# A change to a kernel

A Trainium2 kernel in raw Bass for eight cores. Each change is traced through the code before it is run; then its result is given, and at the end why.

## The inputs

From the reference program:

~~~python
kernel_name = 'mk_rec_standalone_d1_rec_r8_338394'
_drawn_inputs = setup_inputs
def setup_inputs(seed: int=0):
    np.random.seed(seed)
    _w = jnp.asarray
    def _rec_inputs():
        import jax
        import jax.numpy as jnp
        _rk = jax.random.key(seed)
        r_dense_features = -0.000520686 + 1.00062 * jax.random.normal(jax.random.fold_in(_rk, 1), (2048, 512), jnp.float32)
        r_sparse_features = jax.random.randint(jax.random.fold_in(_rk, 2), (26, 2048, 50), 0, 12500, jnp.int32)
        return (r_dense_features, r_sparse_features)
    r_dense_features, r_sparse_features = _rec_inputs()
    def _L0_rec_setup():
        import jax, jax.numpy as jnp
        import numpy as np
        NUM_TABLES = 26
        NUM_EMB = 12500
        EMB_DIM = 64
        DENSE_DIM = 512
        BATCH = 512
        BAG = 50
        HIDDEN_OUT = 512
        def _mlp(x, w1, b1, w2, b2):
            h = jax.nn.relu(x @ w1.T + b1)
            return jax.nn.relu(h @ w2.T + b2)
        key = jax.random.key(seed)
        ks = jax.random.split(key, 12)
        dense_features = jax.random.normal(ks[0], (BATCH, DENSE_DIM), dtype=jnp.float32)
        sparse_features = jax.random.randint(ks[1], (NUM_TABLES, BATCH, BAG), 0, NUM_EMB, dtype=jnp.int64)
        emb_tables = jax.random.normal(ks[2], (NUM_TABLES, NUM_EMB, EMB_DIM), dtype=jnp.float32) * 0.01
        d_w1 = jax.random.normal(ks[3], (DENSE_DIM, DENSE_DIM), dtype=jnp.float32) * (1.0 / np.sqrt(DENSE_DIM))
        d_b1 = jnp.zeros((DENSE_DIM,), dtype=jnp.float32)
        d_w2 = jax.random.normal(ks[4], (EMB_DIM, DENSE_DIM), dtype=jnp.float32) * (1.0 / np.sqrt(DENSE_DIM))
        d_b2 = jnp.zeros((EMB_DIM,), dtype=jnp.float32)
        feat_dim = EMB_DIM * NUM_TABLES + EMB_DIM
        o_w1 = jax.random.normal(ks[5], (HIDDEN_OUT, feat_dim), dtype=jnp.float32) * (1.0 / np.sqrt(feat_dim))
        o_b1 = jnp.zeros((HIDDEN_OUT,), dtype=jnp.float32)
        o_w2 = jax.random.normal(ks[6], (1, HIDDEN_OUT), dtype=jnp.float32) * (1.0 / np.sqrt(HIDDEN_OUT))
        o_b2 = jnp.zeros((1,), dtype=jnp.float32)
        return dict(dense_features=dense_features, sparse_features=sparse_features, emb_tables=emb_tables, d_w1=d_w1, d_b1=d_b1, d_w2=d_w2, d_b2=d_b2, o_w1=o_w1, o_b1=o_b1, o_w2=o_w2, o_b2=o_b2)
    _L0_rec_all = _L0_rec_setup()
    _L0_rec_in = {k: v for k, v in _L0_rec_all.items() if k in ('emb_tables', 'd_w1', 'd_b1', 'd_w2', 'd_b2', 'o_w1', 'o_b1', 'o_w2', 'o_b2')}
    del _L0_rec_all
    return {'r_dense_features': r_dense_features, 'r_sparse_features': r_sparse_features, 'L0_rec_emb_tables': _L0_rec_in['emb_tables'], 'L0_rec_d_w1': _L0_rec_in['d_w1'], 'L0_rec_d_b1': _L0_rec_in['d_b1'], 'L0_rec_d_w2': _L0_rec_in['d_w2'], 'L0_rec_d_b2': _L0_rec_in['d_b2'], 'L0_rec_o_w1': _L0_rec_in['o_w1'], 'L0_rec_o_b1': _L0_rec_in['o_b1'], 'L0_rec_o_w2': _L0_rec_in['o_w2'], 'L0_rec_o_b2': _L0_rec_in['o_b2']}
def setup_inputs(seed=0):
    import zlib
    import numpy as np
    out = dict(_drawn_inputs(seed))
    spreads = {'L0_rec_d_b1': (0.0, 0.1), 'L0_rec_d_b2': (0.0, 0.1), 'L0_rec_o_b1': (0.0, 0.1)}
    factors = {}
    for name, (base, spread) in spreads.items():
        noise = np.random.default_rng([zlib.crc32(name.encode()), seed]).standard_normal(out[name].shape)
        drawn = base * np.exp(spread * noise) if base else spread * noise
        out[name] = jnp.asarray(drawn.astype(out[name].dtype))
    for name, factor in factors.items():
        out[name] = (out[name] * factor).astype(out[name].dtype)
    return out
~~~

## The kernel

This version passes the check below.

~~~python
from contextlib import ExitStack
import numpy as np
import concourse.bass as bass
import concourse.mybir as mybir
P = 128
ALU = mybir.AluOpType
ACT = mybir.ActivationFunctionType
AXX = mybir.AxisListType.X
F32 = mybir.dt.float32
F32R = mybir.dt.float32r
BF16 = mybir.dt.bfloat16
U8 = mybir.dt.uint8
U16 = mybir.dt.uint16
I32 = mybir.dt.int32
CORES = 8
NT, NV, D = 26, 12500, 64
ROWS, BAG = 2048, 50
DI, HID = 512, 512
NB = ROWS // CORES
UNITS = NB // P
GATHERED = 3
NS = NT - GATHERED
LOW = -(-NV // P)
NVP = P * LOW
PLANES = 2
ROW_BLOCK = 7
ROW_BLOCKS = LOW // ROW_BLOCK
PIECE = 4 * ROW_BLOCK
PIECES = -(-LOW // PIECE)
SPLITS = PIECES - 1
PAIRS = NB // 2
HALF = 64
IDX_ROWS = HALF + BAG
K1 = IDX_ROWS + 1
ONES = float(np.uint32(0x3F803F80).view(np.float32))
SHIFTS = float(np.uint32(0x4B004B00).view(np.float32))
PAD = 1 << 14
SECOND = 256.0
CP = 8
CC = 2 * CP
CHUNKS = PAIRS // CP
IDX_TABLES = 2
STRIDE = 128
SLOTS = 2
ROUND_CHUNKS = 4
ROUND_PAIRS = ROUND_CHUNKS * CP
ROUNDS = CHUNKS // ROUND_CHUNKS
HOTS = 2
SCRATCH_BYTES = 8192
RING = 2
LATE = 1
ACT_LEAD = 4
DENSE_FIRST = 3
DENSE_LAST = DENSE_FIRST + 9
FIRST_HIDDEN = DENSE_LAST + 8
DENSE_PIECE = PIECES - 2
GATHERS = GATHERED * UNITS
GROUP = 5
GROUPS = BAG // GROUP
GROUP_RING = 6
ADDS = GROUPS - 1
TURN_STEP = 2
W_RING = 2
assert LOW == ROW_BLOCKS * ROW_BLOCK and NB % P == 0 and 2 * D == P \
    and LOW <= STRIDE and ROW_BLOCKS == CHUNKS - 2 and BAG % GROUP == 0
GATHERS = GATHERED * UNITS
IDX_LOADS = -(-NS // IDX_TABLES)
COUNTED_STEPS = NS * CHUNKS
STEPS = COUNTED_STEPS + LATE + ROW_BLOCKS + 1
def place(k):
    return (k + ROW_BLOCKS) % CHUNKS
def rows_of(m):
    first = m % PIECES * PIECE
    return first, min(PIECE, LOW - first)
def split_piece(s):
    return PIECES * (s // SPLITS) + s % SPLITS
def blocks_through(m):
    first, rows = rows_of(m)
    return ROW_BLOCKS * (m // PIECES) + (first + rows) // ROW_BLOCK
def piece_due(m):
    return CHUNKS * (m // PIECES + 1) + LATE + rows_of(m)[0] // ROW_BLOCK
def unit_step(g):
    return min(ROUND_CHUNKS * (add_round(ADDS * (g + 1) - 1) + 1), COUNTED_STEPS + ROW_BLOCKS // 2)
def add_round(n):
    group = GROUPS * (n // ADDS) + n % ADDS + 1
    return (8 * (group + 1) + 4) // 5
def schedule():
    features = {}
    for t in range(NS - 1):
        features["counted", t] = CHUNKS * (t + 2)
    features["counted", NS - 1] = STEPS - 1
    for g in range(GATHERS):
        features["gathered", g] = unit_step(g) + TURN_STEP + 4
    return features, sorted(features, key=features.get)
def build():
    nc = bass.Bass("TRN2", target_bir_lowering=False, dynamic_dma_scratch_size=SCRATCH_BYTES)
    def dram(name, shape, dt=F32, kind="ExternalInput"):
        return nc.dram_tensor(name, shape, dt, kind=kind).ap()
    tables = dram("tables", [NT, NVP, D])
    pair_idx = dram("pair_idx", [IDX_LOADS, IDX_ROWS, IDX_TABLES, PAIRS], I32)
    bag_idx_in = dram("bag_idx", [P, GATHERS * BAG], I32)
    dense_t = dram("dense_t", [DI, NB])
    dw1_t = dram("dw1_t", [DI, DI])
    dw2_t = dram("dw2_t", [DI, D])
    db1 = dram("db1", [P, DI // P])
    db2 = dram("db2", [D, 1])
    ow1_first = dram("ow1_first", [D + 1, HID])
    ow1_counted = dram("ow1_counted", [NS, P, HID])
    ow1_gathered = dram("ow1_gathered", [GATHERED * D, HID])
    ow2_in = dram("ow2", [P, HID])
    ob2_in = dram("ob2", [P, 1])
    out = dram("out", [NB, 1], kind="ExternalOutput")
    with ExitStack() as ctx:
        def sb(name, shape, dt):
            return ctx.enter_context(nc.sbuf_tensor(name, shape, dt))
        def sem(name):
            return ctx.enter_context(nc.semaphore(name))
        raw = sb("raw", [P, LOW, D], F32)
        planes = sb("planes", [P, RING, PIECE, PLANES, D], F32)
        counts = sb("counts", [P, CHUNKS, ROW_BLOCK, CHUNKS, CC], F32)
        hot_high = sb("hot_high", [P, HOTS, ROUND_PAIRS // 2, P, 2], BF16)
        hot_low = sb("hot_low", [P, HOTS, ROUND_PAIRS // 2, LOW, 2], BF16)
        idx = sb("idx", [P, IDX_TABLES, PAIRS], I32)
        high = sb("high", [P, 2, PAIRS], U16)
        low = sb("low", [P, 2, PAIRS], U16)
        iota = sb("iota", [P, P, 2], U16)
        ident = sb("ident", [P, P], F32)
        feat_t = sb("feat_t", [P, W_RING, NB], F32)
        w1 = sb("w1", [P, W_RING, HID], F32)
        w_ends = sb("w_ends", [P, HID], F32)
        bag_idx = sb("bag_idx_sb", [P, GATHERS * BAG], I32)
        rows_in = sb("rows_in", [P, GROUP_RING, GROUP * D], F32)
        bag_part = sb("bag_part", [P, GROUP * D], F32)
        base = bag_part[:, 0:GATHERS * BAG].bitcast(I32)
        dense_out = sb("dense_out", [D + 1, NB], F32)
        b1 = sb("b1", [P, DI // P], F32)
        b2 = sb("b2", [D, 1], F32)
        ob2 = sb("ob2_sb", [P, 1], F32)
        y = sb("y", [P, UNITS], F32)
        y_rows = sb("y_rows", [UNITS, P], F32)
        slots = ctx.enter_context(nc.psum_tensor("slots", [P, SLOTS, CP * STRIDE], F32))
        hidden = [ctx.enter_context(nc.psum_tensor(f"hidden{k}", [P, 512], F32)) for k in range(UNITS)]
        acc = ctx.enter_context(nc.psum_tensor("acc", [P, 512], F32))
        turned = ctx.enter_context(nc.psum_tensor("turned", [P, 512], F32))
        consts_set = sem("consts_set")
        iota_ready = sem("iota_ready")
        ident_ready = sem("ident_ready")
        tails_set = sem("tails_set")
        idx_loaded = sem("idx_loaded")
        digits_set = sem("digits_set")
        piece_loaded = [sem(f"piece_loaded{i}") for i in range(PIECES)]
        piece_rounded = sem("piece_rounded")
        piece_split = sem("piece_split")
        hots_set = sem("hots_set")
        weighted_second = sem("weighted_second")
        slot_filled = sem("slot_filled")
        slot_emptied = sem("slot_emptied")
        rows_summed = sem("rows_summed")
        sums_copied = sem("sums_copied")
        gathered_summed = sem("gathered_summed")
        gathered_copied = sem("gathered_copied")
        bag_idx_loaded = sem("bag_idx_loaded")
        base_set = sem("base_set")
        rows_ready = sem("rows_ready")
        group_landed = [sem(f"group_landed{i}") for i in range(GROUP_RING)]
        group_added = sem("group_added")
        dense_loaded = sem("dense_loaded")
        dense_product = sem("dense_product")
        dense_done = sem("dense_done")
        ones_set = sem("ones_set")
        w_loaded = [sem(f"w_loaded{i}") for i in range(W_RING)]
        first_w_loaded = sem("first_w_loaded")
        last_w_loaded = sem("last_w_loaded")
        first_hidden_added = sem("first_hidden_added")
        hidden_added = sem("hidden_added")
        hidden_ready = sem("hidden_ready")
        final_step = sem("final_step")
        y_turned = sem("y_turned")
        y_stored = sem("y_stored")
        x_t = w1[:, :, :].rearrange("p a o -> p (a o)").rearrange("p (b n) -> p b n", b=4)
        late_rows = raw[:, rows_of(DENSE_PIECE)[0]:, :].rearrange("p l d -> p (l d)")
        dw1 = [late_rows[:, b * DI:(b + 1) * DI] for b in range(4)]
        dw2 = late_rows[:, 4 * DI:4 * DI + 4 * D].rearrange("p (b o) -> p b o", b=4)
        dense_hid = [feat_t[:, 0, :], feat_t[:, 1, :], w_ends[:, 0:NB], w_ends[:, NB:2 * NB]]
        weighted = hot_high[:, :, :, :, :].rearrange("p a b c e -> p (a b c e)").bitcast(F32)[:, 0:UNITS * HID] \
            .rearrange("p (k o) -> p k o", k=UNITS)
        block = ctx.enter_context(nc.Block())
        PIECES_ALL = NS * PIECES
        features, order = schedule()
        place_of = {f: n for n, f in enumerate(order)}
        def stored(t, k):
            if t % 2 == 0:
                return counts[:, 0:ROW_BLOCKS, :, place(k), :]
            return counts[:, place(k), :, 0:ROW_BLOCKS, :].rearrange("p r a n -> p a r n")
        def counted_row(t, a, r):
            return counts[:, a, r, :, :] if t % 2 == 0 else counts[:, :, r, a, :]
        def feature_rows(f):
            return PLANES * D if f[0] == "counted" else D
        def hidden_step(f, k):
            if f[0] == "gathered":
                return features[f] if f[1] % UNITS == k else None
            return min(features[f] + k, STEPS - 1)
        gathered_bank = turned[0:D, 0:P]
        @block.sync
        def _(sp):
            def load_idx(i):
                if i >= 1:
                    sp.wait_ge(digits_set, 2 * IDX_TABLES * i)
                sp.dma_start(idx[0:IDX_ROWS, :, :], pair_idx[i]).then_inc(idx_loaded, 16)
            def load_piece(m):
                first, rows = rows_of(m)
                t, q = divmod(m, PIECES)
                if t >= 1 and q == SPLITS:
                    sp.wait_ge(rows_summed, ROW_BLOCKS * t)
                elif t >= 1:
                    sp.wait_ge(piece_split, SPLITS * (t - 1) + q + 1)
                elif q >= DENSE_PIECE:
                    sp.wait_ge(dense_product, 5)
                sp.dma_start(raw[:, first:first + rows, :],
                             tables[m // PIECES].rearrange("(p l) d -> p l d", l=LOW)[:, first:first + rows, :]) \
                  .then_inc(piece_loaded[q], 16)
            def load_weights(n):
                if n >= W_RING:
                    sp.wait_ge(hidden_added, n - W_RING + 1)
                else:
                    sp.wait_ge(dense_product, 4)
                kind, i = order[n]
                rows = feature_rows(order[n])
                src = ow1_counted[i] if kind == "counted" else ow1_gathered[D * (i // UNITS):D * (i // UNITS + 1), :]
                sp.dma_start(w1[0:rows, n % W_RING, :], src).then_inc(w_loaded[n % W_RING], 16)
            load_idx(0)
            sp.wait_ge(dense_loaded, 16 * 5)
            weights = 0
            for m in range(PIECES_ALL):
                t, q = divmod(m, PIECES)
                while weights < len(order) and t >= 1 and \
                        (weights < W_RING or features[order[weights - W_RING]] + 2 < piece_due(m - PIECES)):
                    load_weights(weights)
                    weights += 1
                load_piece(m)
                if q == 0 and t % IDX_TABLES == 0 and t // IDX_TABLES + 1 < IDX_LOADS:
                    load_idx(t // IDX_TABLES + 1)
                if m == DENSE_PIECE:
                    sp.dma_start(w_ends[0:D + 1, :], ow1_first).then_inc(first_w_loaded, 16)
                    sp.dma_start(ob2[:, :], ob2_in).then_inc(last_w_loaded, 16)
                if (t, q) == (2, 0):
                    sp.wait_ge(first_hidden_added, 1)
                    sp.dma_start(w_ends[:, :], ow2_in).then_inc(last_w_loaded, 16)
            for n in range(weights, len(order)):
                load_weights(n)
            sp.wait_ge(final_step, 2 * UNITS + 1)
            sp.dma_start(out.rearrange("(k p) a -> k (p a)", p=P), y_rows[:, :]).then_inc(y_stored, 16)
            sp.wait_ge(y_stored, 16)
        @block.gpsimd
        def _(pool):
            pool.iota(iota[:, :, :], pattern=[[1, P], [0, 2]], base=0, channel_multiplier=0).then_inc(iota_ready, 1)
            pool.dma_start(bag_idx[:, :], bag_idx_in).then_inc(bag_idx_loaded, 16)
            pool.wait_ge(iota_ready, 1)
            tails = hot_high[96:P, :, :, :, :].rearrange("p a b c e -> p a (b c e)").bitcast(F32)
            for i in range(HOTS):
                pool.memset(tails[:, i, :], ONES).then_inc(tails_set, 1)
                pool.wait_ge(tails_set, i + 1)
            pool.memset(dense_out[D:D + 1, :], 1.0).then_inc(ones_set, 1)
            pool.wait_ge(ones_set, 1)
            pool.memset(ident[:, :], 0.0).then_inc(consts_set, 1)
            pool.wait_ge(consts_set, 1)
            pool.affine_select(out=ident[:, :], in_=ident[:, :], compare_op=ALU.not_equal, fill=1.0,
                               base=0, pattern=[[-1, P]], channel_multiplier=1).then_inc(ident_ready, 1)
            pool.wait_ge(ident_ready, 1)
            pool.iota(base.rearrange("p (t n) -> p t n", t=GATHERED), pattern=[[NVP, GATHERED], [0, UNITS * BAG]],
                      base=NS * NVP, channel_multiplier=0).then_inc(base_set, 1)
            pool.wait_ge(base_set, 1)
            pool.wait_ge(bag_idx_loaded, 16)
            pool.tensor_tensor(bag_idx[:, :], bag_idx[:, :], base, ALU.add).then_inc(rows_ready, 1)
            pool.wait_ge(rows_ready, 1)
            all_rows = tables.rearrange("t v d -> (t v) d")
            for m in range(GATHERS * GROUPS):
                if m >= GROUP_RING:
                    g, k = divmod(m - GROUP_RING, GROUPS)
                    pool.wait_ge(group_added, ADDS * g + max(k, 1))
                for n in range(m * GROUP, (m + 1) * GROUP):
                    j = n % GROUP
                    pool.indirect_dma_start(rows_in[:, m % GROUP_RING, j * D:(j + 1) * D], None, all_rows,
                                            bass.IndirectOffsetOnAxis(ap=bag_idx[:, n:n + 1], axis=0)) \
                        .then_inc(group_landed[m % GROUP_RING], 16)
            for i in range(GROUP_RING):
                pool.wait_ge(group_landed[i], 16 * GROUP * len(range(i, GATHERS * GROUPS, GROUP_RING)))
        @block.tensor
        def _(pe):
            def count_chunk(step):
                r = step // ROUND_CHUNKS
                if step % ROUND_CHUNKS == 0:
                    pe.wait_ge(weighted_second, r + 1)
                if step >= SLOTS:
                    pe.wait_ge(slot_emptied, step - SLOTS + 1)
                for i in range(CP):
                    pair = CP * (step % ROUND_CHUNKS) + i
                    last = pe.matmul(slots[:, step % SLOTS, i * STRIDE:i * STRIDE + LOW],
                                     hot_high[0:K1, r % HOTS, pair // 2, :, pair % 2],
                                     hot_low[0:K1, r % HOTS, pair // 2, :, pair % 2], start=True, stop=True)
                last.then_inc(slot_filled, 1)
            def sum_rows(t, a):
                if a == 0 and t == NS - 1:
                    pe.wait_ge(slot_emptied, CHUNKS * (t + 1))
                if a == 0 and t >= 1:
                    pe.wait_ge(sums_copied, t)
                q, first = divmod(a * ROW_BLOCK, PIECE)
                m = PIECES * t + q
                split = SPLITS * t + q
                if first == 0 and q < SPLITS:
                    pe.wait_ge(piece_split, split + 1)
                elif first == 0:
                    pe.wait_ge(piece_loaded[q], 16 * (t + 1))
                for r in range(ROW_BLOCK):
                    row = a * ROW_BLOCK + r
                    if q < SPLITS:
                        mm = pe.matmul(acc[:, 0:NB], planes[:, split % RING, first + r, :, :].rearrange("p s d -> p (s d)").bitcast(F32R),
                                       counted_row(t, a, r).bitcast(F32R), start=(row == 0), stop=False)
                    else:
                        half = row % 2
                        mm = pe.matmul(acc[half * D:(half + 1) * D, 0:NB], raw[:, row, :], counted_row(t, a, r),
                                       start=False, stop=(row >= LOW - 2))
                mm.then_inc(rows_summed, 1)
            def dense_product_of(o, b):
                if o == 0 and b == 0:
                    pe.wait_ge(dense_loaded, 16 * 5)
                if o >= 2 and b == 0:
                    pe.wait_ge(dense_done, o - 1 if o < 4 else 4)
                if o < 4:
                    mm = pe.matmul(hidden[o % 2][:, 0:NB], dw1[b][:, o * P:(o + 1) * P], x_t[:, b, :],
                                   start=(b == 0), stop=(b == 3))
                else:
                    mm = pe.matmul(hidden[0][0:D, 0:NB], dw2[:, b, :], dense_hid[b], start=(b == 0), stop=(b == 3))
                if b == 3:
                    mm.then_inc(dense_product, 1)
            def turn_gathered(g):
                if g == 0:
                    pe.wait_ge(ident_ready, 1)
                pe.wait_ge(group_added, ADDS * (g + 1))
                if g > 0:
                    pe.wait_ge(gathered_copied, g)
                for j in range(GROUP):
                    mm = pe.matmul(gathered_bank, bag_part[:, j * D:(j + 1) * D], ident[:, :],
                                   start=(j == 0), stop=(j == GROUP - 1))
                mm.then_inc(gathered_summed, 1)
            def add_hidden(f, k):
                n = place_of[f]
                rows = feature_rows(f)
                cols = slice(k * P, (k + 1) * P) if f[0] == "counted" else slice(0, P)
                if k == 0 or f[0] == "gathered":
                    pe.wait_ge(w_loaded[n % W_RING], 16 * (n // W_RING + 1))
                    if f[0] == "counted":
                        pe.wait_ge(sums_copied, f[1] + 1)
                    else:
                        pe.wait_ge(gathered_copied, f[1] + 1)
                mm = pe.matmul(hidden[k][:, :], feat_t[0:rows, n % W_RING, cols], w1[0:rows, n % W_RING, :],
                               start=False, stop=(n == len(order) - 1))
                if n == len(order) - 1:
                    mm.then_inc(hidden_ready, 1)
                elif k == UNITS - 1 or f[0] == "gathered":
                    mm.then_inc(hidden_added, 1)
            def first_hidden():
                pe.wait_ge(first_w_loaded, 16)
                pe.wait_ge(ones_set, 1)
                pe.wait_ge(dense_done, 5)
                for k in range(UNITS):
                    mm = pe.matmul(hidden[k][:, :], dense_out[:, k * P:(k + 1) * P], w_ends[0:D + 1, :], start=True, stop=False)
                mm.then_inc(first_hidden_added, 1)
            def turn_y():
                pe.wait_ge(final_step, 2 * UNITS)
                pe.matmul(turned[0:UNITS, 0:P], y[:, :], ident[:, :], start=True, stop=True).then_inc(y_turned, 1)
            for step in range(STEPS):
                if step < COUNTED_STEPS:
                    count_chunk(step)
                for b in range(4):
                    if DENSE_FIRST <= step - b // 2 < DENSE_FIRST + 8 and (step - b // 2 - DENSE_FIRST) % 2 == 0:
                        dense_product_of((step - b // 2 - DENSE_FIRST) // 2, b)
                    if step == DENSE_LAST + b // 2:
                        dense_product_of(4, b)
                if step == FIRST_HIDDEN:
                    first_hidden()
                t, a = divmod(step - LATE, CHUNKS)
                if t >= 1 and a < ROW_BLOCKS:
                    sum_rows(t - 1, a)
                for g in range(GATHERS):
                    if step == unit_step(g) + TURN_STEP:
                        turn_gathered(g)
                for f in order:
                    for k in range(UNITS):
                        if hidden_step(f, k) == step:
                            add_hidden(f, k)
            turn_y()
        @block.scalar
        def _(act):
            act.dma_start(x_t[:, :, :], dense_t.rearrange("(b p) n -> p b n", p=P)).then_inc(dense_loaded, 16)
            act.dma_start(late_rows[:, 0:4 * DI].rearrange("p (b o) -> p b o", b=4),
                          dw1_t.rearrange("(b p) o -> p b o", p=P)).then_inc(dense_loaded, 16)
            act.dma_start(dw2[:, :, :], dw2_t.rearrange("(b p) o -> p b o", p=P)).then_inc(dense_loaded, 16)
            act.dma_start(b1[:, :], db1).then_inc(dense_loaded, 16)
            act.dma_start(b2[:, :], db2).then_inc(dense_loaded, 16)
            act.wait_ge(iota_ready, 1)
            act.activation(y[:, 0:1], iota[:, 0:1, 0], ACT.Copy)
            def dense_layer(o):
                act.wait_ge(dense_product, o + 1)
                if o < 4:
                    dst, src, bias = dense_hid[o], hidden[o % 2][:, 0:NB], b1[:, o:o + 1]
                else:
                    dst, src, bias = dense_out[0:D, :], hidden[0][0:D, 0:NB], b2[:, 0:1]
                act.activation(dst, src, ACT.Relu, bias=bias).then_inc(dense_done, 1)
            def round_piece(n):
                m = split_piece(n)
                first, rows = rows_of(m)
                act.wait_ge(piece_loaded[m % PIECES], 16 * (m // PIECES + 1))
                if n >= RING:
                    act.wait_ge(rows_summed, blocks_through(split_piece(n - RING)))
                act.activation(planes[:, n % RING, 0:rows, 0, :].bitcast(F32R), raw[:, first:first + rows, :], ACT.Copy) \
                    .then_inc(piece_rounded, 1)
            def features_free(f):
                if place_of[f] >= W_RING:
                    act.wait_ge(hidden_added, place_of[f] - W_RING + 1)
            def copy_sums(t):
                act.wait_ge(rows_summed, ROW_BLOCKS * (t + 1))
                features_free(("counted", t))
                act.activation(feat_t[:, place_of["counted", t] % W_RING, :], acc[:, 0:NB], ACT.Copy) \
                    .then_inc(sums_copied, 1)
            def copy_gathered(g):
                act.wait_ge(gathered_summed, g + 1)
                features_free(("gathered", g))
                act.activation(feat_t[0:D, place_of["gathered", g] % W_RING, 0:P], gathered_bank, ACT.Copy) \
                    .then_inc(gathered_copied, 1)
            def take_counts(step):
                t, k = divmod(step, CHUNKS)
                assert place(k) >= ROW_BLOCKS or LATE + place(k) < k
                act.wait_ge(slot_filled, step + 1)
                src = slots[:, step % SLOTS, :].bitcast(U8).rearrange("p (i l s) -> p l i s", i=CP, s=4)[:, 0:LOW, :, 0:2] \
                    .rearrange("p (a r) i s -> p a r i s", r=ROW_BLOCK)
                act.activation(stored(t, k).bitcast(F32R).rearrange("p a r (i s) -> p a r i s", s=2), src, ACT.Copy) \
                    .then_inc(slot_emptied, 1)
            pieces = 0
            for i in range(COUNTED_STEPS):
                while pieces < NS * SPLITS and piece_due(split_piece(pieces)) <= i + ACT_LEAD:
                    round_piece(pieces)
                    pieces += 1
                take_counts(i)
                for o in range(5):
                    if i == (DENSE_FIRST + 2 * o if o < 4 else DENSE_LAST) + 2:
                        dense_layer(o)
                if i % CHUNKS == LATE + ROW_BLOCKS and i >= CHUNKS:
                    copy_sums(i // CHUNKS - 1)
                for g in range(GATHERS):
                    if i == unit_step(g) + TURN_STEP + 2:
                        copy_gathered(g)
            for n in range(pieces, NS * SPLITS):
                round_piece(n)
            copy_gathered(GATHERS - 1)
            copy_sums(NS - 1)
        @block.vector
        def _(dve):
            rows = slice(0, IDX_ROWS)
            def split_high(t):
                dve.wait_ge(idx_loaded, 16 * (t // IDX_TABLES + 1))
                dve.tensor_scalar(high[rows, t % 2, :], idx[rows, t % IDX_TABLES, :], 1.0 / LOW, -(LOW - 1) / (2 * LOW),
                                  ALU.mult, ALU.add).then_inc(digits_set, 1)
            def split_low(t):
                dve.wait_ge(digits_set, 2 * t + 1)
                dve.scalar_tensor_tensor(low[rows, t % 2, :], high[rows, t % 2, :], -float(LOW), idx[rows, t % IDX_TABLES, :],
                                         ALU.mult, ALU.add).then_inc(digits_set, 1)
            def compare(dst, size, digit, r):
                t, h = divmod(r, ROUNDS)
                shape = [IDX_ROWS, ROUND_PAIRS // 2, size, 2]
                a = iota[rows, 0:size, :].unsqueeze(1).to_broadcast(shape)
                b = digit[rows, t % 2, h * ROUND_PAIRS:(h + 1) * ROUND_PAIRS].rearrange("p (b e) -> p b e", e=2) \
                    .unsqueeze(2).to_broadcast(shape)
                return dve.tensor_tensor(dst, a, b, ALU.is_equal)
            def high_one_hots(r):
                if r % ROUNDS == 0:
                    dve.wait_ge(digits_set, 2 * (r // ROUNDS) + 1)
                compare(hot_high[rows, r % HOTS, :, :, :], P, high, r).then_inc(hots_set, 1)
            def low_one_hots(r):
                if r % ROUNDS == 0:
                    dve.wait_ge(digits_set, 2 * (r // ROUNDS) + 2)
                compare(hot_low[rows, r % HOTS, :, :, :], LOW, low, r).then_inc(hots_set, 1)
            def weight_second(r):
                second = hot_low[HALF:IDX_ROWS, r % HOTS, :, :, :].rearrange("p b l e -> p (b l e)")
                dve.wait_ge(hots_set, 2 * (r + 1))
                dve.tensor_scalar(second, second, SECOND, None, ALU.mult).then_inc(weighted_second, 1)
            def take_rest(n):
                m = split_piece(n)
                first, rows = rows_of(m)
                dve.wait_ge(piece_rounded, n + 1)
                dve.tensor_tensor(planes[:, n % RING, 0:rows, 1, :].bitcast(F32R), raw[:, first:first + rows, :],
                                  planes[:, n % RING, 0:rows, 0, :], ALU.subtract) \
                    .then_inc(piece_split, 1)
            def add_group(g, k):
                m = GROUPS * g + k
                if k == 1:
                    dve.wait_ge(group_landed[(m - 1) % GROUP_RING], 16 * GROUP * ((m - 1) // GROUP_RING + 1))
                    if g > 0:
                        dve.wait_ge(gathered_summed, g)
                else:
                    dve.wait_ge(group_added, ADDS * g + k - 1)
                dve.wait_ge(group_landed[m % GROUP_RING], 16 * GROUP * (m // GROUP_RING + 1))
                before = rows_in[:, (m - 1) % GROUP_RING, :] if k == 1 else bag_part[:, :]
                dve.tensor_tensor(bag_part[:, :], before, rows_in[:, m % GROUP_RING, :], ALU.add).then_inc(group_added, 1)
            dve.memset(hot_low[96:P, :, :, :, :].rearrange("p a b l e -> p (a b l e)").bitcast(F32), SHIFTS)
            split_high(0)
            split_low(0)
            dve.wait_ge(iota_ready, 1)
            pieces, adds = 0, 0
            for r in range(NS * ROUNDS):
                t, i = divmod(r, ROUNDS)
                ahead = i == ROUNDS - 2 and t + 1 < NS
                if ahead:
                    split_high(t + 1)
                if r >= HOTS:
                    dve.wait_ge(slot_filled, ROUND_CHUNKS * (r - HOTS + 1))
                low_one_hots(r)
                if ahead:
                    split_low(t + 1)
                if r < HOTS:
                    dve.wait_ge(tails_set, r + 1)
                high_one_hots(r)
                weight_second(r)
                while pieces < NS * SPLITS and piece_due(split_piece(pieces)) < ROUND_CHUNKS * (r + 1):
                    take_rest(pieces)
                    pieces += 1
                while adds < GATHERS * ADDS and add_round(adds) == r:
                    add_group(adds // ADDS, adds % ADDS + 1)
                    adds += 1
            for n in range(pieces, NS * SPLITS - 1):
                take_rest(n)
            for n in range(adds, GATHERS * ADDS):
                add_group(n // ADDS, n % ADDS + 1)
            take_rest(NS * SPLITS - 1)
            dve.wait_ge(last_w_loaded, 16 * 2)
            for k in range(UNITS):
                n = 2 * k
                dve.wait_ge(hidden_ready, k + 1)
                dve.scalar_tensor_tensor(weighted[:, k, :], hidden[k][:, :], 0.0, w_ends[:, :], ALU.max, ALU.mult) \
                    .then_inc(final_step, 1)
                dve.wait_ge(final_step, n + 1)
                dve.tensor_reduce(y[:, k:k + 1], weighted[:, k, :], AXX, ALU.add).then_inc(final_step, 1)
            dve.wait_ge(y_turned, 1)
            dve.tensor_scalar(y_rows[:, :], turned[0:UNITS, 0:P], ob2[0:UNITS, 0:1], 0.0, ALU.add, ALU.max) \
                .then_inc(final_step, 1)
    return nc
def kernel(r_dense_features, r_sparse_features, L0_rec_emb_tables, L0_rec_d_w1, L0_rec_d_b1, L0_rec_d_w2, L0_rec_d_b2,
           L0_rec_o_w1, L0_rec_o_b1, L0_rec_o_w2, L0_rec_o_b2):
    from concourse.bass_utils import run_bass_kernel_spmd
    def lay(a):
        return np.ascontiguousarray(np.asarray(a))
    dense, sparse = np.asarray(r_dense_features), np.asarray(r_sparse_features)
    tables = np.zeros((NT, NVP, D), np.float32)
    tables[:, :NV] = np.asarray(L0_rec_emb_tables)
    ow1_t = np.asarray(L0_rec_o_w1).T
    shared = {
        "tables": tables,
        "dw1_t": lay(np.asarray(L0_rec_d_w1).T),
        "dw2_t": lay(np.asarray(L0_rec_d_w2).T),
        "db1": lay(np.asarray(L0_rec_d_b1).reshape(DI // P, P).T),
        "db2": lay(np.asarray(L0_rec_d_b2).reshape(D, 1)),
        "ow1_first": lay(np.concatenate([ow1_t[:D], np.asarray(L0_rec_o_b1).reshape(1, HID)])),
        "ow1_counted": lay(np.concatenate([ow1_t[D:D + NS * D].reshape(NS, D, HID)] * PLANES, axis=1)),
        "ow1_gathered": lay(ow1_t[D + NS * D:]),
        "ow2": lay(np.repeat(np.asarray(L0_rec_o_w2).reshape(1, HID), P, axis=0)),
        "ob2": lay(np.repeat(np.asarray(L0_rec_o_b2).reshape(1, 1), P, axis=0)),
    }
    maps = []
    for c in range(CORES):
        mine = sparse[:, c * NB:(c + 1) * NB, :]
        order = np.concatenate([np.arange(CP * place(k), CP * (place(k) + 1)) for k in range(CHUNKS)])
        bags = mine[:NS].reshape(NS, PAIRS, 2, BAG)[:, order].transpose(2, 0, 3, 1)
        pair_idx = np.full((IDX_LOADS * IDX_TABLES, IDX_ROWS, PAIRS), PAD, np.int32)
        pair_idx[0:NS, 0:BAG] = bags[0]
        pair_idx[0:NS, HALF:IDX_ROWS] = bags[1]
        pair_idx = lay(pair_idx.reshape(IDX_LOADS, IDX_TABLES, IDX_ROWS, PAIRS).transpose(0, 2, 1, 3))
        bag_idx = mine[NS:].reshape(GATHERED, UNITS, P, BAG).transpose(2, 0, 1, 3).reshape(P, GATHERS * BAG)
        maps.append({**shared, "pair_idx": pair_idx, "bag_idx": lay(bag_idx),
                     "dense_t": lay(dense[c * NB:(c + 1) * NB].T)})
    res = run_bass_kernel_spmd(build(), maps, core_ids=list(range(CORES)))
    return np.concatenate([res.results[c]["out"] for c in range(CORES)], axis=0)
~~~

## The check

Each version is built for the chip and then run in the instruction-level simulator with its race detector on. The run must end, and the outputs must be finite and agree with the reference within bounds. A version can fail by a data race, a semaphore race, a deadlock, NaN or inf, wrong values, a read of memory that it has not written, or a refusal by the build. The simulator fills memory that was never written with NaN and refuses most reads of bytes that still belong to an earlier tile.

## Change 1, to the kernel above

~~~diff
--- before.py
+++ after.py
@@ -25,9 +25,11 @@
 PLANES = 2
 ROW_BLOCK = 7
 ROW_BLOCKS = LOW // ROW_BLOCK
-PIECE = 4 * ROW_BLOCK
-PIECES = -(-LOW // PIECE)
+PIECE_ROWS = (4 * ROW_BLOCK, 4 * ROW_BLOCK, 2 * ROW_BLOCK, 4 * ROW_BLOCK)
+PIECE = max(PIECE_ROWS)
+PIECES = len(PIECE_ROWS)
 SPLITS = PIECES - 1
+PIECE_OF = [q for q in range(PIECES) for _ in range(PIECE_ROWS[q])]
 PAIRS = NB // 2
 HALF = 64
 IDX_ROWS = HALF + BAG
@@ -46,6 +48,7 @@
 ROUND_PAIRS = ROUND_CHUNKS * CP
 ROUNDS = CHUNKS // ROUND_CHUNKS
 HOTS = 2
+HIGH_PAIRS = ROUND_PAIRS // 2
 SCRATCH_BYTES = 8192
 RING = 2
 LATE = 1
@@ -60,6 +63,7 @@
 GROUP_RING = 6
 ADDS = GROUPS - 1
 TURN_STEP = 2
+HIDDEN_STEP = 2
 W_RING = 2
 assert LOW == ROW_BLOCKS * ROW_BLOCK and NB % P == 0 and 2 * D == P \
     and LOW <= STRIDE and ROW_BLOCKS == CHUNKS - 2 and BAG % GROUP == 0
@@ -70,8 +74,7 @@
 def place(k):
     return (k + ROW_BLOCKS) % CHUNKS
 def rows_of(m):
-    first = m % PIECES * PIECE
-    return first, min(PIECE, LOW - first)
+    return sum(PIECE_ROWS[:m % PIECES]), PIECE_ROWS[m % PIECES]
 def split_piece(s):
     return PIECES * (s // SPLITS) + s % SPLITS
 def blocks_through(m):
@@ -83,11 +86,11 @@
     return min(ROUND_CHUNKS * (add_round(ADDS * (g + 1) - 1) + 1), COUNTED_STEPS + ROW_BLOCKS // 2)
 def add_round(n):
     group = GROUPS * (n // ADDS) + n % ADDS + 1
-    return (8 * (group + 1) + 4) // 5
+    return 3 * (group + 1) // 2 + 2
 def schedule():
     features = {}
     for t in range(NS - 1):
-        features["counted", t] = CHUNKS * (t + 2)
+        features["counted", t] = CHUNKS * (t + 2) + HIDDEN_STEP
     features["counted", NS - 1] = STEPS - 1
     for g in range(GATHERS):
         features["gathered", g] = unit_step(g) + TURN_STEP + 4
@@ -304,8 +307,9 @@
                     pe.wait_ge(slot_emptied, CHUNKS * (t + 1))
                 if a == 0 and t >= 1:
                     pe.wait_ge(sums_copied, t)
-                q, first = divmod(a * ROW_BLOCK, PIECE)
+                q = PIECE_OF[a * ROW_BLOCK]
                 m = PIECES * t + q
+                first = a * ROW_BLOCK - rows_of(m)[0]
                 split = SPLITS * t + q
                 if first == 0 and q < SPLITS:
                     pe.wait_ge(piece_split, split + 1)
@@ -465,24 +469,27 @@
                 dve.wait_ge(digits_set, 2 * t + 1)
                 dve.scalar_tensor_tensor(low[rows, t % 2, :], high[rows, t % 2, :], -float(LOW), idx[rows, t % IDX_TABLES, :],
                                          ALU.mult, ALU.add).then_inc(digits_set, 1)
-            def compare(dst, size, digit, r):
+            def compare(dst, size, digit, r, first, pairs):
                 t, h = divmod(r, ROUNDS)
-                shape = [IDX_ROWS, ROUND_PAIRS // 2, size, 2]
+                shape = [IDX_ROWS, pairs // 2, size, 2]
                 a = iota[rows, 0:size, :].unsqueeze(1).to_broadcast(shape)
-                b = digit[rows, t % 2, h * ROUND_PAIRS:(h + 1) * ROUND_PAIRS].rearrange("p (b e) -> p b e", e=2) \
+                first += h * ROUND_PAIRS
+                b = digit[rows, t % 2, first:first + pairs].rearrange("p (b e) -> p b e", e=2) \
                     .unsqueeze(2).to_broadcast(shape)
                 return dve.tensor_tensor(dst, a, b, ALU.is_equal)
             def high_one_hots(r):
                 if r % ROUNDS == 0:
                     dve.wait_ge(digits_set, 2 * (r // ROUNDS) + 1)
-                compare(hot_high[rows, r % HOTS, :, :, :], P, high, r).then_inc(hots_set, 1)
+                for first in range(0, ROUND_PAIRS, HIGH_PAIRS):
+                    compare(hot_high[rows, r % HOTS, first // 2:(first + HIGH_PAIRS) // 2, :, :], P, high, r, first, HIGH_PAIRS) \
+                        .then_inc(hots_set, 1)
             def low_one_hots(r):
                 if r % ROUNDS == 0:
                     dve.wait_ge(digits_set, 2 * (r // ROUNDS) + 2)
-                compare(hot_low[rows, r % HOTS, :, :, :], LOW, low, r).then_inc(hots_set, 1)
+                compare(hot_low[rows, r % HOTS, :, :, :], LOW, low, r, 0, ROUND_PAIRS).then_inc(hots_set, 1)
             def weight_second(r):
                 second = hot_low[HALF:IDX_ROWS, r % HOTS, :, :, :].rearrange("p b l e -> p (b l e)")
-                dve.wait_ge(hots_set, 2 * (r + 1))
+                dve.wait_ge(hots_set, (1 + ROUND_PAIRS // HIGH_PAIRS) * (r + 1))
                 dve.tensor_scalar(second, second, SECOND, None, ALU.mult).then_inc(weighted_second, 1)
             def take_rest(n):
                 m = split_piece(n)
~~~

### Trace

1. The diff, hunk by hunk.
 - Pieces: `PIECE_ROWS` = (28, 28, 14, 28) replaces (28, 28, 28, 14). This touches `raw`, `planes`, `rows_of`, `blocks_through` and `piece_due`.
 - `HIGH_PAIRS` = 16 and `HIDDEN_STEP` = 2 are new.
 - `add_round` becomes `3 * (group + 1) // 2 + 2`, which moves the DVE adds, `unit_step`, the turns, the copies and the gathered features.
 - The counted features become `CHUNKS * (t + 2) + HIDDEN_STEP`.
 - `sum_rows` takes q from `PIECE_OF`.
 - `compare` takes `first, pairs`. The high one-hots are built in two instructions, and `hots_set` is awaited at 3(r+1).

2. Pieces. LOW = 98 and 28+28+14+28 = 98. The first rows are 0, 28, 56 and 70. `PIECE_OF[7a]` gives q = 0 for a = 0..3, 1 for 4..7, 2 for 8..9 and 3 for 10..13. `first` is 0 at a = 0, 4, 8 and 10, so each wait on `piece_split` or `piece_loaded[3]` stands in front of its piece's first read. `late_rows` still starts at row 56 and has 42·64 = 2688 floats for the 2304 needed. It spans pieces 2 and 3, both of which wait `dense_product, 5` at t = 0.

3. Is a `planes` slot rewritten too early? `blocks_through` is now 14t+4, 14t+8 and 14t+10. Piece q = 2 is read from planes in blocks 8 and 9 only, so 10 is exact. Rounding starts 4 steps before the due steps 1, 5 and 9. For (t+1, 1) this is offset 17 from base 16(t+1), and block 9 runs at offset 10. There is no cycle. Rows 70..97 take the fp32 branch. Even rows end at 96 and odd rows at 97, so `stop=(row >= LOW - 2)` holds for both halves. Both halves of `acc` were started over all 128 partitions at row 0.

4. Reload of raw piece 3. It waits `rows_summed, ROW_BLOCKS * t`, so all readers of the previous table are done. Pieces 0..2 wait for `piece_split`, which follows both readers (ACT's copy and DVE's subtract).

5. High one-hots. `first` is 0 and 16, the destinations are b = 0:8 and 8:16, and the digits are h·32+0..15 and +16..31. The shape is [114, 8, 128, 2] on both sides. Each round increments `hots_set` once for low and twice for high. At r = 0 the wait is 3, at r = 91 it is 276, and both match the totals. `weighted_second` follows on the in-order DVE queue after that wait, so PE sees both halves finished.

6. Adds. For unit g the first add is at round 15g+5 and the last at 15(g+1)+2. `unit_step(g)` is 60(g+1)+12, giving 72, 132, 192, 252, 312 and 372 (below the 375 cap). The first add of unit g waits `gathered_summed, g`, whose turn is at step 60g+14. DVE has by then built one-hots through step 60g+23 and taken every piece due before 60g+24, so PE can reach it. The last add at round 15(g+1)+2 comes before the turn in round 15(g+1)+3. ACT copies at 76, 136, 196, 256 and 316. The copy for g = 5 would be at 376, past the loop, and the tail makes it once. No deadlock here.

7. The feature order. Counted features fall at 34, 50, 66, 82, ... and 370, with the last at 383. Gathered ones fall at `unit_step + 6` = 78, 138, 198, 258, 318 and 378. Counted t = 14 falls at 16·16+2 = 258, the same step as gathered g = 3. Places: fourteen counted (0..13) and g = 0..2 come first, so counted 14 has place 17. Gathered 3 has place 18, since the sort is stable and the counted keys are inserted first. Counted 15 has place 19.

8. Does the tie break the count of `hidden_added`? `hidden_step` puts counted 14 at `features[f] + k`: k = 0 at 258 and k = 1 at 259. Gathered 3 has 3 % 2 = 1 and runs whole at 258. PE's order is then:
 - step 258: counted 14, k = 0, no increment;
 - step 258: gathered 3, k = 1, `hidden_added` 17 → 18;
 - step 259: count chunk, sum rows, then counted 14, k = 1, `hidden_added` → 19.
 The value 18 is meant to say that place 17 is finished, but it is reached while half of place 17 is still to run.

9. Who waits for 18? `load_weights(19)` does `sp.wait_ge(hidden_added, n - W_RING + 1)` = 18, then a DMA into `w1[0:128, 1, :]` (19 % 2 = 1). Place 17 is also in slot 1, and its k = 1 matmul reads `w1[0:rows, 1, :]` at step 259. Does another wait order the two? SP issues this load before the first piece m with 258+2 < `piece_due(m-4)`. The values are 257, then 261, so m = (16, 1). The preceding wait is for piece (16, 0), `piece_split` 46, which is produced by the split of (15, 0), due at 257. That does not depend on step 259. Nothing orders the DMA write after the matmul's read.

10. Was this possible before? The old features were 16(t+2) and 64(g+1)+10 (385 for the last), so no gathered add fell between the two halves of a counted one. The new near neighbours (78/82, 194/198, 318/322) leave at least 2 steps, so only 258 collides.

11. The other reader of that count is ACT's `features_free` for counted 15, which also waits for 18. Its copy is at i = 271 and follows `take_counts(271)`, which needs `slot_filled` 272. PE's matmuls complete in order, so step 259 is over and `feat_t` is safe. `load_weights(20)` waits for 19, after both features.

12. SP deadlock through weights: a load placed after the reload of piece 3 would be harmful if its feature were needed before offset 14. The features two places earlier at such offsets are 78 and 138, and the features they hold up are at 98 and 162. No cycle.

13. Weighing: the piece split, the two-part one-hots and the earlier adds all close. The tie at step 258 leaves the weight DMA of counted 15 unordered with the second matmul of counted 14 on `w1` slot 1. The detector should report it on any schedule in which the missing order is judged by semaphores. Wrong values are only a possible consequence if the DMA lands first. The forecast is a data race.

Verdict before the run: it fails with a data race (chance of passing: 4 in 100).

### Result

The version failed with a data race.

~~~text
RaceCondition: Single-core race (core 0)
WRITE(w1) without proper synchronization with prior op READ(w1) which is PE instruction #3647, but this WRITE is only synchronized with PE instructions through #3639. The current op is SDMA packets on HWDGE queue of SP (qSPDynamicHW) engines 0,1,2,3,4,5,6,7,8,9,10,11,12,13,14,15 (#97 on engine 0).
Prior Instruction I-5099 :  PE Matmult out=[dt.float32@hidden1_set:[[512, 128], [1, 512]]] in=[dt.float32@w1_set+512:[[1024, 128], [1, 512]], dt.float32@feat_t_set+384:[[512, 128], [1, 128]]] start_tensor_calc=False stop_tensor_calc=False tile_size=(128, 128) tile_position=(0, 0)  update:S[hidden_added]++1
Current Instruction I-237 :  SP DMACopy out=[dt.float32@w1_set+512:[[1024, 128], [1, 512]]] in=[dt.float32@ow1_counted_set+983040:[[512, 128], [1, 512]]] queue=qSPDynamicHW mode=Copy oob_is_err=True cce_op=AluOpType.bypass single_packet=False ant_dge_precooked=True  update:S[w_loaded1]+=16
~~~

## Trying a fix

Steps 8 and 9 found this fault: the write of `w1_set+512` from `ow1_counted_set+983040` (table 15) is ordered only through PE #3639, while #3647 is counted 14's second matmul. Gathered 3 must increment after it; moving gathered features one step later keeps both changes of schedule.

~~~diff
--- before.py
+++ after.py
@@ -94,5 +94,5 @@
     features["counted", NS - 1] = STEPS - 1
     for g in range(GATHERS):
-        features["gathered", g] = unit_step(g) + TURN_STEP + 4
+        features["gathered", g] = unit_step(g) + TURN_STEP + 5
     return features, sorted(features, key=features.get)
 def build():
~~~

Gathered features fall at 79, 139, 199, 259, 319 and 379. At 259 counted 14's second matmul comes first in `order`, so 18 means place 17 is finished and 19 covers gathered 3. Places stay the same, and 379 precedes 383. Some weight loads move behind one more piece load, but their features are at least 15 steps away, so a deadlock is unlikely. A second fault hidden by the first remains the main risk. Chance of passing: 90 in 100.

The patched version passed the check.

The run confirms that the race is gone and that nothing it had hidden shows; the patched version was not run on a chip. The patch cures the fault, since count 18 again comes from the second half of counted 14, and it gives up one step of earliness for all gathered features. At 259 the cure rests on `for f in order`. `HIDDEN_STEP`, or the sort key for ties, was another place to mend.

## Why change 1 failed

The rule that decides the case comes from the wait in `load_weights`: a bare count stands for place order only if the increments occur in place order. Before the change, counted steps of 0 modulo 16 against gathered ones of 10 modulo 16, or 381, protected these lines.

A chip has the same gap, because the Trainium skill's overview orders engines only through semaphores. Whether the DMA lands first is not run.

The trace in hindsight. Steps 7 to 9 decided it, and the message names exactly their pair.

Step 10 is false in "385 for the last": the old `unit_step(5)` is min(388, 375) = 375, so that feature stood at 381. Its conclusion that no old gathered add fell between two counted halves still holds.

Step 9 is false in taking piece (16, 0)'s `piece_split` 46 for the preceding wait. That count does not depend on step 259, but a wait that follows it does. After piece (16, 0), SP runs `load_idx(9)`, which waits `digits_set` 36. `split_low(17)` gives that count in round 66, after DVE's wait for `slot_filled` 260, the count chunk of step 259. Step 9's conclusion still holds: seven matmuls of `sum_rows` and then counted 14, k = 1, follow that chunk.

Step 12's list of offsets leaves out 318, whose load is for counted 19 at step 338. That load also stands after a reload of piece 3, which needs only step 318, so there is still no cycle.

The passing run of the patched version supports steps 2 to 6, on the piece sizes, the halved high one-hots, the add rounds and the absence of deadlock, since those parts stay as they were. No step rested on left-out lines.

To carry over. When a schedule constant moves work that increments one shared counter, list the increments in issue order and check, wherever no other wait orders the reuse, that value n+1 still means item n is complete. Look for ties where one item is split over two steps and another runs whole between its halves.
